# Final attention units: split of softmax-sum work between engines, placement of score-maxima passes, tensor-engine warm-up, and two wait points

A Trainium2 kernel in raw Bass, reviewed for correctness before it was run.

## The reference

~~~python
import numpy as np
import jax
import jax.numpy as jnp
def _softmax(x, axis=-1):
    return jax.nn.softmax(x, axis=axis)
def _gelu(x):
    return jax.nn.gelu(x, approximate=True)
def _silu(x):
    return jax.nn.silu(x)
def _sigmoid(x):
    return jax.nn.sigmoid(x)
def _layernorm(x, axis=-1, eps=1e-05):
    m = jnp.mean(x, axis=axis, keepdims=True)
    v = jnp.var(x, axis=axis, keepdims=True)
    return (x - m) / jnp.sqrt(v + eps)
def _scatter_add(tgt, idx, src, axis=0):
    return tgt.at[idx].add(src)
def _segment_sum(src, seg, n):
    return jax.ops.segment_sum(src, seg, n)
kernel_name = 'mk_sandwich_d1_jaxref_r4_e679bc'
def setup_inputs(seed: int=0):
    np.random.seed(seed)
    _w = jnp.asarray
    def _L0_attn_setup():
        import jax, jax.numpy as jnp
        import numpy as np
        HIDDEN = 512
        N_HEADS = 16
        HEAD_DIM = HIDDEN // N_HEADS
        BATCH = 2
        SEQ = 512
        key = jax.random.key(seed)
        ks = jax.random.split(key, 9)
        std = HIDDEN ** (-0.5)
        inp = {'hidden_states': jax.random.normal(ks[0], (BATCH, SEQ, HIDDEN), dtype=jnp.float32), 'q_w': jax.random.normal(ks[1], (HIDDEN, HIDDEN), dtype=jnp.float32) * std, 'k_w': jax.random.normal(ks[2], (HIDDEN, HIDDEN), dtype=jnp.float32) * std, 'v_w': jax.random.normal(ks[3], (HIDDEN, HIDDEN), dtype=jnp.float32) * std, 'o_w': jax.random.normal(ks[4], (HIDDEN, HIDDEN), dtype=jnp.float32) * std, 'q_b': jnp.zeros((HIDDEN,), dtype=jnp.float32), 'k_b': jnp.zeros((HIDDEN,), dtype=jnp.float32), 'v_b': jnp.zeros((HIDDEN,), dtype=jnp.float32), 'o_b': jnp.zeros((HIDDEN,), dtype=jnp.float32)}
        return inp
    _L0_attn_in = _L0_attn_setup()
    def _L0_ffn_setup():
        import jax, jax.numpy as jnp
        import numpy as np
        HIDDEN = 512
        INTER = 2048
        BATCH, LOCAL_SEQ = (2, 1024)
        key = jax.random.key(seed)
        k1, k2, k3 = jax.random.split(key, 3)
        h_shard = jax.random.normal(k1, (BATCH, LOCAL_SEQ, HIDDEN), dtype=jnp.float32)
        w_gate_up = jax.random.normal(k2, (2 * INTER, HIDDEN), dtype=jnp.float32) * 0.02
        w_down = jax.random.normal(k3, (HIDDEN, INTER), dtype=jnp.float32) * 0.02
        return {'h_shard': h_shard, 'w_gate_up': w_gate_up, 'w_down': w_down}
    _L0_ffn_in = _L0_ffn_setup()
    _d = {'L0_attn_hidden_states': _L0_attn_in['hidden_states'], 'L0_attn_q_w': _L0_attn_in['q_w'], 'L0_attn_k_w': _L0_attn_in['k_w'], 'L0_attn_v_w': _L0_attn_in['v_w'], 'L0_attn_o_w': _L0_attn_in['o_w'], 'L0_attn_q_b': _L0_attn_in['q_b'], 'L0_attn_k_b': _L0_attn_in['k_b'], 'L0_attn_v_b': _L0_attn_in['v_b'], 'L0_attn_o_b': _L0_attn_in['o_b'], 'L0_ffn_w_gate_up': _L0_ffn_in['w_gate_up'], 'L0_ffn_w_down': _L0_ffn_in['w_down']}
    _x0 = _d['L0_attn_hidden_states']
    _d['L0_attn_hidden_states'] = jax.random.normal(jax.random.fold_in(jax.random.key(seed), 1), (2, 1024, 512), dtype=_x0.dtype)
    del _x0
    return _d
def reference(L0_attn_hidden_states, L0_attn_q_w, L0_attn_k_w, L0_attn_v_w, L0_attn_o_w, L0_attn_q_b, L0_attn_k_b, L0_attn_v_b, L0_attn_o_b, L0_ffn_w_gate_up, L0_ffn_w_down):
    def _L0_attn_ref(hidden_states, q_w, k_w, v_w, o_w, q_b, k_b, v_b, o_b):
        import jax, jax.numpy as jnp
        import numpy as np
        HIDDEN = 512
        N_HEADS = 16
        HEAD_DIM = HIDDEN // N_HEADS
        BATCH = 2
        SEQ = 512
        b, s, _ = hidden_states.shape
        def proj(w, bias):
            y = hidden_states @ w.T + bias
            return y.reshape(b, s, N_HEADS, HEAD_DIM).transpose(0, 2, 1, 3)
        q = proj(q_w, q_b)
        k = proj(k_w, k_b)
        v = proj(v_w, v_b)
        scale = 1.0 / jnp.sqrt(jnp.float32(HEAD_DIM))
        scores = jnp.einsum('bhqd,bhkd->bhqk', q, k) * scale
        qi = jnp.arange(s)[:, None]
        ki = jnp.arange(s)[None, :]
        scores = jnp.where(ki > qi, -jnp.inf, scores)
        attn = jax.nn.softmax(scores.astype(jnp.float32), axis=-1).astype(q.dtype)
        out = jnp.einsum('bhqk,bhkd->bhqd', attn, v)
        out = out.transpose(0, 2, 1, 3).reshape(b, s, HIDDEN)
        return out @ o_w.T + o_b
    def _L0_ffn_ref(h_shard, w_gate_up, w_down):
        import jax, jax.numpy as jnp
        import numpy as np
        HIDDEN = 512
        INTER = 2048
        BATCH, LOCAL_SEQ = (2, 1024)
        batch, local_seq, hidden = h_shard.shape
        gate_up = jnp.einsum('bsh,oh->bso', h_shard, w_gate_up)
        gate, up = jnp.split(gate_up, 2, axis=-1)
        h = jax.nn.silu(gate) * up
        out = jnp.einsum('bsi,hi->bsh', h, w_down)
        return out
    x = L0_attn_hidden_states
    x = x + _layernorm(_L0_attn_ref(_layernorm(x, axis=-1), L0_attn_q_w, L0_attn_k_w, L0_attn_v_w, L0_attn_o_w, L0_attn_q_b, L0_attn_k_b, L0_attn_v_b, L0_attn_o_b), axis=-1)
    x = x + _layernorm(_L0_ffn_ref(_layernorm(x, axis=-1), L0_ffn_w_gate_up, L0_ffn_w_down), axis=-1)
    return x
_drawn_inputs = setup_inputs
def setup_inputs(seed=0):
    import zlib
    import numpy as np
    out = dict(_drawn_inputs(seed))
    spreads = {'L0_attn_q_b': (0.0, 0.1),
     'L0_attn_k_b': (0.0, 0.1),
     'L0_attn_v_b': (0.0, 0.1),
     'L0_attn_o_b': (0.0, 0.1)}
    factors = {}
    for name, (base, spread) in spreads.items():
        noise = np.random.default_rng([zlib.crc32(name.encode()), seed]).standard_normal(out[name].shape)
        drawn = base * np.exp(spread * noise) if base else spread * noise
        out[name] = jnp.asarray(drawn.astype(out[name].dtype))
    for name, factor in factors.items():
        out[name] = (out[name] * factor).astype(out[name].dtype)
    return out
~~~

## The kernel before

This version passed the check below.

Parts that the change does not touch are left out, as marked.

~~~python
import concourse.bass as bass
from concourse import mybir
from contextlib import ExitStack
import numpy as np
F32 = mybir.dt.float32
F32R = mybir.dt.float32r
BF16 = mybir.dt.bfloat16
ALU = mybir.AluOpType
ACT = mybir.ActivationFunctionType
P = 128
BATCH, SEQ, HID = 2, 1024, 512
HEADS, HD = 16, 32
INTER = 2048
KT = HID // P
TT = SEQ // P
CH = 512
NCH = SEQ // CH
UNITS = HEADS // 2
QK_ROWS = 3 * HD
ROWS = QK_ROWS + 2
SCALE = float(1.0 / np.sqrt(np.float32(HD)))
MASKED = -1.0e30
EPS = 1e-5
RING = 4
X_SLOTS = 5
DMA = 16
CHUNKS = INTER // P
BLK = 512
BLOCKS = BATCH * SEQ // BLK
BT = BLK // P
GU = 2 * P
SETS = 2
BUSY = 2 * P
BUSY_AT_TILE = {1: 7, 2: 7, 3: 7, TT + 15: 3}
HALF = P * TT // SETS
SET = ((0, 3, 4, 7), (1, 2, 5, 6))
FOUR = (slice(0, 4, 3), slice(1, 3))
ROUNDS = [
# ... lines 39 to 48 left out
NR = len(ROUNDS)
assert all(sum(n for _, _, n in pieces) * P == CH for pieces in ROUNDS)
assert sum(n for pieces in ROUNDS for _, _, n in pieces) == TT * (TT + 1) // 2
DIAGONALS = [sum(kt == t for kt, t, _ in pieces) for pieces in ROUNDS]
FIRST = (0, 3)
LAST_OF_Q0, LAST_OF_K0 = 2, 6
EARLY_VALUES, LATE_VALUES = (0, 1, 3, 2, 4), (5, 6, 7, 8)
RINGED = [r for r in range(NR) if r not in FIRST]
P_SLOTS = 4
ADDED_AFTER = {0: 1, 1: 3, 3: 4, 4: 4, 2: 5, 5: 6, 6: 7, 7: 8, 8: 10}
NADD = 10
MAXES = [(0, 2, 1), (0, 3, 1), (1, 3, 1), (1, 2, 1), (1, 1, 1), (0, 0, 1), (0, 1, 1), (1, 0, 1),
         (1, 4, 2), (0, 5, 2), (1, 5, 2), (1, 6, 2), (0, 4, 2), (0, 6, 2), (0, 7, 2), (1, 7, 2)]
assert sorted(m[:2] for m in MAXES) == [(h, t) for h in range(2) for t in range(TT)]
MAX_OFF = [sum(m[2] for m in MAXES[:n]) for n in range(len(MAXES))]
BANKS_MAX = sum(m[2] for m in MAXES)
BANKS_OF_LAST = MAXES[-1][2]
NEEDS_REST = TT
EARLY = 6
SPLIT_K = 2
STACK_DMAS = 6
ALL_UNITS = BATCH * UNITS
HI_OF_PARTS = (0, 4, 6)
LAG_X = 3
START = [("X", 0), ("X", 1), ("X", 2), ("X", 3), ("V", 0), ("X", 4), ("X", 5), ("P", (0, 0)), ("X", 6), ("X", 7), ("V", 1), ("P", (0, 1)),
# ... lines 74 to 76 left out
AFTER_MAXIMA, AFTER_ROWS = 6, 7
WIDE_VALUES = (5, AFTER_MAXIMA, AFTER_ROWS)
# ... lines 79 to 84 left out
START_AT = {item: sum(banks_of(*before) for before in START[:n]) for n, item in enumerate(START)}
START_USES = sum(banks_of(*item) for item in START)
assert all(START_AT[item] % RING + banks_of(*item) <= RING for item in START if item[0] == "M")
REST_TILES = {1: (0, 1), 2: (2, 3), 3: (4, 5), 4: (6, 7)}
REST_AFTER = 12
SUM_BANKS = 2
V_STEPS = (-1, -1, -1, 2, 4, 6, 8, 9)
LAG_T = (3, 3)
EARLY_CHUNKS, PARKED = 4, 2
STD = 5
PAIR1 = CHUNKS + STD
ALL_GU = PAIR1 + CHUNKS
B_SEQ = [("D", 13), ("D", 14), ("D", 15), ("D", 5), ("G", 0), ("D", 6), ("D", 7), ("G", 1), ("D", 0), ("D", 8), ("G", 2), ("D", 1), ("D", 9),
         ("G", 3), ("D", 2), ("D", 10), ("G", 4), ("D", 3), ("D", 11), ("D", 12), ("W", 0), ("D", 4)]
B_DOWNS = [c for kind, c in B_SEQ if kind == "D"]
assert sorted(B_DOWNS) == list(range(CHUNKS))
PAIR_RING = ((4, 6, 5, 7), (0, 2, 1, 3))
OUT_BANKS = ((0, 1, 2, 3), PAIR_RING[0], (4, 5, 6, 7), PAIR_RING[1])
S1, S2, S3, S4 = range(4)
T1, T3, T2, T4 = range(4)
T_STEPS = 8
T_MADE = {T1: 3, T3: 5, T2: 6, T4: 8}
T_HI_AFTER = {("D", 1): (0,), ("D", 9): (1,), ("D", 2): (2,), ("D", 10): (3,)}
T_REST_AFTER = {("D", 1): (0,), ("D", 9): (1,), ("D", 2): (2,), ("D", 10): (3,)}
T_STEPS_AFTER = {("D", 5): (0,), ("D", 6): (1, 2), ("D", 7): (3,), ("D", 8): (4, 5, 6, 7)}
PER_PAIR, SUMS = 7, 7
B_SLOTS = 4
WHOLE = ((0, 0, KT), (1, 0, KT))
AFTER_TILE = {("O", 0): (0, ((1, KT // 2, KT),)), ("O", 3): (1, WHOLE), ("O", 7): (2, ((0, 0, KT // 2),)), ("T", 4): (2, ((0, KT // 2, KT), (1, 0, KT))), ("T", 5): (3, ((0, 0, KT),)), ("T", 6): (3, ((1, 0, KT // 2),)),
              ("T", 7): (3, ((1, KT // 2, KT),))}
MID = [("V", t) for t, _s in enumerate(V_STEPS) if _s < 0]
END = []
# ... lines 117 to 124 left out
BEFORE_SUMS = 2
BETWEEN = {("V", 2): (0,), ("T", 4): (1, 2), ("V", 6): (3,)}
def has_sums(g):
    return g >= 0 and g % UNITS > 0
def row_uses(g):
    if g == UNITS:
        return 0
    return NCH + (banks_of("V", AFTER_ROWS) if g == 0 else 0)
def use_body(g):
    use = START_USES
    for before in range(g):
        use += row_uses(before) + (BANKS_MAX if before + 1 < ALL_UNITS else 0) + SUM_BANKS * has_sums(before) + len(REST_TILES.get(before, ()))
        if before % UNITS == UNITS - 1:
            use += NCH + SUM_BANKS + len(MID)
    return use
def maxima_ahead_of_sums(g):
    return 2 if g + 2 == ALL_UNITS else EARLY
def summed_by_pe(g):
    return {ALL_UNITS - 3: (7, 8), ALL_UNITS - 2: (7, 8), ALL_UNITS - 1: (7, 8)}.get(g, ())
def adds_ahead_of_pe(g):
    return NADD * g + (7 if summed_by_pe(g) else NADD)
def use_of_max(g, n):
    if g == 0:
        return START_AT["M", n]
    rest = len(REST_TILES.get(g - 1, ())) if n >= REST_AFTER else 0
    return use_body(g - 1) + row_uses(g - 1) + MAX_OFF[n] + (SUM_BANKS * has_sums(g - 1) if n >= maxima_ahead_of_sums(g - 1) else 0) + rest
def use_of_rest(g, t):
    return use_of_max(g + 1, REST_AFTER) - len(REST_TILES[g]) + REST_TILES[g].index(t)
def use_of_rows(g):
    return USE_MID - NCH if g == UNITS else use_body(g)
def use_of_sums(g):
    if g % UNITS < UNITS - 1:
        return use_body(g + 1) + NCH + (MAX_OFF[maxima_ahead_of_sums(g + 1)] if g + 2 < ALL_UNITS else 0)
    if g + 1 < ALL_UNITS:
        return USE_MID + BEFORE_SUMS
    return use_body(g) + NCH + SUM_BANKS
USE_MID = use_body(UNITS) - SUM_BANKS - len(MID)
USE_END = use_of_sums(ALL_UNITS - 1) + 2
USES = USE_END + len(END)
assert use_body(0) % 2 == 0
def late_of(g, c):
    return 1 if g == 1 else 2 + NCH * (g - 2) + c
def use_of_p(g, c):
    return START_AT["P", (g, c)]
def use_of_xt(e):
    return START_AT["X", e]
def use_of(kind, b, t):
    if kind == "V" and b == 0:
        return START_USES + NCH if t == AFTER_ROWS else START_AT["V", t]
    if kind == "V" or b == 0:
        n = MID.index((kind, t))
# ... lines 176 to 186 left out
def added(g, r):
    return NADD * g + ADDED_AFTER[r]
NORMS = TT + 2 * BATCH * TT
ROOTS = TT + 1 + BATCH * (TT + 1)
# ... lines 191 to 206 left out
def build(nc, x, qk_w, v_w, o_w, v_b, o_b, gu_w, dn_w, x1_dram, out):
    ctx = ExitStack()
    with ctx:
        def sb(stack, name, shape, dt=F32):
            return stack.enter_context(nc.sbuf_tensor(name, shape, dt))
        def sem(name):
            return ctx.enter_context(nc.semaphore(name))
# ... lines 214 to 222 left out
        with att:
            q_stack = sb(att, "q_stack", [P, 2, 2, SEQ], F32R)
            k_stack = sb(att, "k_stack", [P, 2, 2, SEQ], F32R)
            st_hi = sb(att, "st_hi", [P, NCH, CH], F32R)
            st_lo = sb(att, "st_lo", [P, NCH, CH], F32R)
            qk_raw = sb(att, "qk_raw", [P, KT * P])
            qk_hi = sb(att, "qk_hi", [P, 2, KT, P], F32R)
# ... lines 230 to 304 left out
        ps = ctx.enter_context(nc.psum_tensor("ps", [P, 8, CH], F32))
        ps_cols = ps.rearrange("p b c -> p (b c)")
        ST_BANK, ACC_BANK, LATE_BANK = RING, RING + 2, RING + 3
# ... lines 308 to 311 left out
        G_BANK, U_BANK = 4, 6
# ... lines 313 to 324 left out
        T_WHOLE = {0: (T1, 0, 0), 1: (T3, 0, 1), 3: (T2, 1, 1), 6: (T4, 1, 0)}
        T_LESS = {2: (T1, T3, T1, 2), 4: (T3, T2, T3, 4), 5: (T2, T2, T1, 5), 7: (T4, T4, T2, 7)}
# ... lines 327 to 411 left out
        def _(sp):
# ... lines 413 to 467 left out
            def residual(b, extra):
                sp.wait_ge(p_used, 2 * UNITS * (b + 1))
                sp.wait_ge(p_added, NADD * UNITS * (b + 1))
                if b + 1 < BATCH:
                    sp.wait_ge(m_loaded, DMA * (UNITS + 1))
# ... lines 473 to 589 left out
        def _(pool):
# ... lines 591 to 618 left out
            def add_up(g):
                def slot(r):
                    return p_ring[ring_slot(g, r)]
                pool.wait_ge(p_ready, scored(g, 0, 1))
                if g:
                    pool.wait_ge(bank_full, use_of_sums(g - 1) + SUM_BANKS)
                nc.gpsimd.tensor_copy(p_sum[:, :, 0:P], firsts[:, 0, :, 0:P]).then_inc(p_added, 1)
                pool.wait_ge(p_ready, scored(g, 1, 1))
                nc.gpsimd.tensor_tensor(p_sum[:, :, P:CH], firsts[:, 0, :, P:CH], slot(1)[:, :, 0:3 * P], ALU.add).then_inc(p_added, 1)
                pool.wait_ge(p_added, NADD * g + 2)
                nc.gpsimd.tensor_tensor(p_sum[:, :, 3 * P:CH], p_sum[:, :, 3 * P:CH], slot(1)[:, :, 3 * P:CH], ALU.add).then_inc(p_added, 1)
                if UNITS <= g < ALL_UNITS - 2:
                    of_tokens(g - UNITS)
                pool.wait_ge(p_ready, scored(g, 4, 1))
                nc.gpsimd.tensor_tensor(p_sum[:, :, CH:SEQ], firsts[:, 1], slot(4), ALU.add).then_inc(p_added, 1)
                pool.wait_ge(p_added, NADD * g + 4)
                ends = p_sum.rearrange("p h (a n) -> p h a n", n=CH)[:, :, :, 2 * P:CH]
                nc.gpsimd.tensor_tensor(ends, ends, slot(2).rearrange("p h (a n) -> p h a n", n=2 * P), ALU.add).then_inc(p_added, 1)
                for r in (5, 6) if summed_by_pe(g) else (5, 6, 7):
                    pool.wait_ge(p_ready, scored(g, r, 1))
                    pool.wait_ge(p_added, NADD * g + r)
                    nc.gpsimd.tensor_tensor(p_sum[:, :, CH:SEQ], p_sum[:, :, CH:SEQ], slot(r), ALU.add).then_inc(p_added, 1)
                if summed_by_pe(g):
                    return
                pool.wait_ge(p_ready, scored(g, 8, 1))
                pool.wait_ge(p_added, NADD * g + 8)
                nc.gpsimd.tensor_tensor(p_sum[:, :, 5 * P:SEQ], p_sum[:, :, 5 * P:SEQ], slot(8)[:, :, 0:3 * P], ALU.add).then_inc(p_added, 1)
                pool.wait_ge(p_added, NADD * g + 9)
                nc.gpsimd.tensor_tensor(p_sum[:, :, 7 * P:SEQ], p_sum[:, :, 7 * P:SEQ], slot(8)[:, :, 3 * P:CH], ALU.add).then_inc(p_added, 1)
            def split_attn(b, k):
                pool.wait_ge(bank_free, use_of_sums(b * UNITS + 2 * k + 1) + 2)
                split(xt_hi[:, b, k, :], xt_lo[:, b, k, :], attn[:, k, :], attn_split)
            def gu_rest(n):
                s = n % 2
# ... lines 653 to 700 left out
                if n == 0:
                    qk_rest(1)
                    pool.wait_ge(rest_summed, TT)
                    nc.gpsimd.tensor_scalar(rest_less[:, :], rest_sum[:, :], -1.0 / HID, None, ALU.mult).then_inc(rest_centre, 1)
                    qk_rest(2)
            for b in range(BATCH):
                for u in range(UNITS):
                    g = b * UNITS + u
                    if b + 1 < BATCH and u >= UNITS - 2:
                        k = u - (UNITS - 2)
                        pool.wait_ge(attn_part_hi, k + 1)
                        nc.gpsimd.tensor_tensor(xt_lo[:, b, k, :], attn[:, k, :], xt_hi[:, b, k, :].bitcast(F32), ALU.subtract).then_inc(attn_split, 1)
                    if g + 1 == ALL_UNITS:
                        pool.wait_ge(bank_full, use_of_sums(g - 1) + SUM_BANKS)
                        gu_rest(0)
                        pool.wait_ge(p_added, NADD * ALL_UNITS)
                        gu_rest(1)
                        of_tokens(T_STEPS - 2)
                    if g + 3 < ALL_UNITS:
                        qk_rest(g + 3)
                    if g + 1 < ALL_UNITS:
                        add_up(g)
                if b + 1 < BATCH:
                    split_attn(b, KT - 2)
                for t in range(TT):
                    e = b * TT + t
                    n = TT + e
                    pool.wait_ge(x_loaded[n % X_SLOTS], DMA * (n // X_SLOTS + 1))
                    pool.wait_ge(y_ready, e + 1)
                    if e >= 2:
                        pool.wait_ge(x1_stored[e % 2], DMA * (e // 2))
# ... lines 732 to 808 left out
        def _(act):
# ... lines 810 to 812 left out
            def hi_of_xt(b, t, use):
                act.wait_ge(bank_full, use + 1)
                nc.scalar.activation(xt_hi[:, b, :, t * P:(t + 1) * P], ps[:, use % RING].rearrange("p (k c) -> p k c", k=KT),
                                     ACT.Copy).then_inc(xt_hi_ready, 1)
            def hi_of_proj(g, c, use=None):
# ... lines 818 to 864 left out
            def exps(g, r):
                if r in FIRST:
                    if g:
                        act.wait_ge(p_used, used(g - 1, r))
                        act.wait_ge(p_added, added(g - 1, r + 1))
                    to = firsts[:, FIRST.index(r)]
                else:
                    before = ring_before(g, r)
                    if before is not None:
                        act.wait_ge(p_used, used(*before))
                        act.wait_ge(p_added, added(*before))
                    to = p_ring[ring_slot(g, r)]
                for h in range(2):
                    act.wait_ge(score_full, scored(g, r, h))
                    nc.scalar.activation(to[:, h], ps[:, score_bank(g, r, h)], ACT.Exp, scale=SCALE).then_inc(p_ready, 1)
            def copy_acc(g):
                act.wait_ge(p_used, 2 * (g + 1))
                if g:
                    act.wait_ge(bank_free, use_of_sums(g - 1) + SUM_BANKS)
                nc.scalar.activation(outs[:, :], ps[:, ACC_BANK], ACT.Copy).then_inc(acc_read, 1)
            def hi_of_attn(b, c):
                g = (b + 1) * UNITS - 1
# ... lines 887 to 1156 left out
        def _(vec):
# ... lines 1158 to 1178 left out
            def lo_of_xt(b, t, use):
                tiles_lo[0] += 1
                vec.wait_ge(xt_hi_ready, tiles_lo[0])
                cols = slice(t * P, (t + 1) * P)
                nc.vector.tensor_tensor(xt_lo[:, b, :, cols], ps[:, use % RING].rearrange("p (k c) -> p k c", k=KT),
                                        xt_hi[:, b, :, cols].bitcast(F32), ALU.subtract).then_inc(bank_free, 1)
            def lo_of_proj(g, c, use=None):
                vec.wait_ge(st_hi_ready, NCH * g + c + 1)
                bank, free = (LATE_BANK, late_free) if use is None else (use % RING, bank_free)
                nc.vector.scalar_tensor_tensor(st_lo[:, c, :], ps[:, bank], qk_bias[:, g % UNITS:g % UNITS + 1], st_hi[:, c, :].bitcast(F32),
                                               ALU.add, ALU.subtract).then_inc(free, 1)
            def values(b, t):
                use = use_of("V", b, t)
                vec.wait_ge(bank_full, use + 1)
                if b and t == 0:
                    vec.wait_ge(p_used, 2 * UNITS * b)
                nc.vector.tensor_tensor(v[:, t, :], ps[:, use % RING], v_bias[:, :], ALU.add).then_inc(bank_free, 1 if b else banks_of("V", t))
            def maxima(g, tiles):
                for n in tiles:
                    h, t, banks = MAXES[n]
                    first = use_of_max(g, n)
                    vec.wait_ge(bank_full, first + banks)
                    scores = ps_cols[:, first % RING * CH:first % RING * CH + (t + 1) * P]
                    nc.vector.tensor_tensor_reduce(out=scores, in0=scores, in1=mask_q[:, SEQ - (t + 1) * P:], scale=1.0, scalar=MASKED,
                                                   op0=ALU.add, op1=ALU.max, accum_out=m_full[:, t, h:h + 1]).then_inc(bank_free, banks)
            def negated(g):
                use = use_of_rows(g)
                vec.wait_ge(bank_free, use if g else use_of_max(0, len(MAXES) - 1) + BANKS_OF_LAST)
                negative = ps[:, use % RING, 0:2 * TT].rearrange("p (h t) -> p h t", h=2)
                m_hi, m_lo = (m_cols[:, n * 2 * TT:(n + 1) * 2 * TT].rearrange("p (h t) -> p h t", h=2) for n in range(2))
                m = m_full.rearrange("p t h -> p h t")
                nc.vector.tensor_scalar(negative.bitcast(F32R), m, -1.0, None, ALU.mult).then_inc(dve_unit, 1)
                vec.wait_ge(dve_unit, g + 1)
                nc.vector.tensor_copy(m_hi, negative).then_inc(m_ready, 1)
                nc.vector.scalar_tensor_tensor(m_lo, m, -1.0, negative, ALU.mult, ALU.subtract).then_inc(m_ready, 1)
            def max_rows(g):
                use = use_of_rows(g)
                vec.wait_ge(bank_full, use + NCH)
                if g:
                    vec.wait_ge(m_loaded, DMA * g)
                nc.vector.tensor_copy(m_rows, ps[0:2 * 2 * TT, use % RING, 0:P]).then_inc(m_copied, 1)
                vec.wait_ge(m_copied, g + 1)
                vec.sem_inc(bank_free, NCH)
            def normalise(g, c):
                use, w = use_of_sums(g), HALF // NCH
                cols = slice(c * w, (c + 1) * w) if c is not None else slice(0, HALF)
                fours = slice(c, c + 1) if c is not None else slice(0, NCH)
                vec.wait_ge(bank_full, use + SUM_BANKS)
                sums = ps[:, use % RING, cols]
                columns = ps[:, (use + 1) % RING, cols]
                vec.wait_ge(bank_free, use)
                blocks = w // HD if c is not None else HALF // HD
                step(nc.vector.transpose(columns, sums))
                step(nc.vector.reciprocal(inverse[:, 0:blocks], columns.rearrange("p (b r) -> p b r", r=HD)[:, :, 0]))
                step(nc.vector.transpose(sums, inverse[:, 0:blocks].unsqueeze(2).broadcast_to([P, blocks, HD])))
                to = attn[(g % 2) * 2 * HD:(g % 2 + 1) * 2 * HD, g % UNITS // 2].rearrange("p (a f n) -> p a f n", f=4, n=P)
                vec.wait_ge(acc_read, g + 1)
                for half in range(SETS):
                    part = slice(half * 2 * HD, (half + 1) * 2 * HD)
                    done = nc.vector.tensor_tensor(to[:, fours, FOUR[half]], outs[part, cols].rearrange("p (a f n) -> p a f n", f=2, n=P),
                                                   ps[part, use % RING, cols].rearrange("p (a f n) -> p a f n", f=2, n=P), ALU.mult)
                if c == 0:
                    done.then_inc(half_normalised, 1)
                else:
                    done.then_inc(bank_free, SUM_BANKS)
            def add_up(g):
                def slot(r):
                    return p_ring[ring_slot(g, r)]
                vec.wait_ge(p_ready, scored(g, 0, 1))
                nc.vector.tensor_copy(p_sum[:, :, 0:P], firsts[:, 0, :, 0:P]).then_inc(p_added, 1)
                vec.wait_ge(p_ready, scored(g, 1, 1))
                nc.vector.tensor_tensor(p_sum[:, :, P:CH], firsts[:, 0, :, P:CH], slot(1)[:, :, 0:3 * P], ALU.add).then_inc(p_added, 1)
                vec.wait_ge(p_added, NADD * g + 2)
                nc.vector.tensor_tensor(p_sum[:, :, 3 * P:CH], p_sum[:, :, 3 * P:CH], slot(1)[:, :, 3 * P:CH], ALU.add).then_inc(p_added, 1)
                vec.wait_ge(p_ready, scored(g, 4, 1))
                nc.vector.tensor_tensor(p_sum[:, :, CH:SEQ], firsts[:, 1], slot(4), ALU.add).then_inc(p_added, 1)
                vec.wait_ge(p_added, NADD * g + 4)
                ends = p_sum.rearrange("p h (a n) -> p h a n", n=CH)[:, :, :, 2 * P:CH]
                nc.vector.tensor_tensor(ends, ends, slot(2).rearrange("p h (a n) -> p h a n", n=2 * P), ALU.add).then_inc(p_added, 1)
                for r in (5, 6):
                    vec.wait_ge(p_ready, scored(g, r, 1))
                    vec.wait_ge(p_added, NADD * g + r)
                    nc.vector.tensor_tensor(p_sum[:, :, CH:SEQ], p_sum[:, :, CH:SEQ], slot(r), ALU.add).then_inc(p_added, 1)
            def lo_of_attn(b, c):
                vec.wait_ge(attn_hi_ready, NCH * b + c + 1)
                cols = slice(c * CH, (c + 1) * CH)
                nc.vector.tensor_tensor(xt_lo[:, b, KT - 1, cols], attn[:, KT - 1, cols], xt_hi[:, b, KT - 1, cols].bitcast(F32),
                                        ALU.subtract).then_inc(attn_last_split, 1)
            def lo_of_part(b, k):
                vec.wait_ge(attn_part_hi, (KT - 1) * b + k)
                nc.vector.tensor_tensor(xt_lo[:, b, k, :], attn[:, k, :], xt_hi[:, b, k, :].bitcast(F32), ALU.subtract).then_inc(attn_split, 1)
            def body(g):
# ... lines 1271 to 1277 left out
                if g == 0:
                    scales_of_rest()
                    values(0, AFTER_ROWS)
                if not ahead:
                    for k in range(KT - 2):
                        lo_of_part(BATCH - 1, k)
                if ahead:
                    maxima(g + 1, range(maxima_ahead_of_sums(g)))
                if projected and g != UNITS:
                    lo_of_proj(g + 2, 0)
                if not ahead:
                    normalise(g - 1, None)
                    add_up(g)
# ... lines 1291 to 1295 left out
                if projected:
                    lo_of_proj(g + 2, 1)
                for t in REST_TILES.get(g, ()):
                    lo_of_xt(1, t, use_of_rest(g, t))
                if ahead:
# ... lines 1301 to 1316 left out
            def residual(b):
# ... lines 1318 to 1320 left out
                for t in range(TT + lag):
                    e, e1 = b * TT + t, b * TT + t - 1
                    first, second = t < TT, 1 <= t <= TT
                    if first:
                        use = use_of("O", b, t)
                        vec.wait_ge(bank_full, use + 1)
                        if t == 0:
                            vec.wait_ge(o_bias_loaded, DMA * (b + 1))
                        nc.vector.tensor_tensor(y[:, e % 2, :], ps[:, use % RING], o_bias, ALU.add).then_inc(bank_free, 1)
                    if b + 1 == BATCH and t == TT + 2:
                        hidden(0)
# ... lines 1332 to 1532 left out
        def _(pe):
            def three(dst, hi, lo, r_hi, r_lo, start, stop):
                nc.tensor.matmul(dst, hi, r_hi, start=start, stop=False)
                nc.tensor.matmul(dst, hi, r_lo, start=False, stop=False)
                return nc.tensor.matmul(dst, lo, r_hi, start=False, stop=stop)
            def keep_busy(bank, turns):
                for _ in range(turns):
                    nc.tensor.matmul(ps[:, bank, 0:BUSY], ident_bf[:, :], mask_q[:, 0:BUSY], start=True, stop=True)
            def ring(use):
                if use >= RING:
                    pe.wait_ge(bank_free, use - RING + 1)
                return ps[:, use % RING]
            def transpose_x(n, use):
# ... lines 1546 to 1581 left out
            def first_pass(g, n):
# ... lines 1583 to 1589 left out
                for half in range(banks):
                    bank = ps[:, (use + half) % RING]
                    width = min(CH, (t + 1) * P - half * CH)
                    last = nc.tensor.matmul(bank[:, 0:width], q_stack[0:QK_ROWS, s, h, t * P:(t + 1) * P],
                                            k_stack[0:QK_ROWS, s, h, half * CH:half * CH + width], start=True, stop=True)
                last.then_inc(bank_full, banks)
            def transpose_maxima(g):
                pe.wait_ge(m_ready, 2 * (g + 1))
                use = use_of_rows(g)
                ring(use + NCH - 1)
                nc.tensor.matmul(ps[0:2 * 2 * TT, use % RING, 0:P], m_cols[:, :], ident_r[:, :], start=True, stop=True).then_inc(bank_full, NCH)
            def scores(g, r):
                s = g % 2
                if r == 0:
                    pe.wait_ge(m_loaded, DMA * (g + 1))
                for h in range(2):
# ... lines 1606 to 1612 left out
                    for kt, t, n in ROUNDS[r]:
                        if kt == t:
                            diagonals.append(at_col)
                        last = nc.tensor.matmul(bank[:, at_col:at_col + n * P], k_stack[0:ROWS, s, h, kt * P:(kt + 1) * P],
                                                q_stack[0:ROWS, s, h, t * P:(t + n) * P], start=at_col == 0, stop=not DIAGONALS[r])
                        at_col += n * P
                    if len(diagonals) == 1:
# ... lines 1620 to 1625 left out
            def by_round(g, r, bank, left, start, stop):
                p = firsts[:, FIRST.index(r)] if r in FIRST else p_ring[ring_slot(g, r)]
                at_tile = 0
                for kt, t, n in ROUNDS[r]:
                    for half in range(SETS):
                        mine = [q for q in range(t, t + n) if q in SET[half]]
                        if not mine:
                            continue
                        j, jn = SET[half].index(mine[0]), len(mine)
# ... lines 1635 to 1642 left out
            def values(g, rounds):
                u = g % UNITS
                if rounds[0] == 0:
                    if u == 0:
                        pe.wait_ge(bank_free, use_of("V", g // UNITS, TT - 1) + 1)
                    if g:
                        pe.wait_ge(acc_read, g)
                pe.wait_ge(p_ready, scored(g, max(rounds), 1))
                for r in rounds:
# ... lines 1652 to 1654 left out
            def sums_of_round(g, r, start=False, stop=False):
                pe.wait_ge(p_ready, scored(g, r, 1))
                return by_round(g, r, use_of_sums(g) % RING, lambda kt, h: ones[:, :], start, stop)
            def sums_of_added(g, fours, start, stop):
                pe.wait_ge(p_added, adds_ahead_of_pe(g))
                cols = slice(fours.start * 2 * P, fours.stop * 2 * P)
                for half in range(SETS):
                    for h in range(2):
                        rows = slice((half * 2 + h) * HD, (half * 2 + h + 1) * HD)
                        moving = p_sum[:, h].rearrange("p (a f n) -> p a f n", f=4, n=P)[:, fours, FOUR[half]]
                        last = nc.tensor.matmul(ps[rows, use_of_sums(g) % RING, cols], ones[:, :], moving, start=start, stop=stop)
                return last
            def total(g):
                ring(use_of_sums(g))
                rounds = summed_by_pe(g)
                if rounds:
                    sums_of_added(g, slice(1, 2), True, False)
                    for r in rounds:
                        last = sums_of_round(g, r)
                    last.then_inc(p_added, NADD * (g + 1) - adds_ahead_of_pe(g))
                sums_of_added(g, slice(0, 1 if rounds else 2), not rounds, True).then_inc(bank_full, SUM_BANKS)
            def body(g):
                ahead, projected = g + 1 < ALL_UNITS, g + 2 < ALL_UNITS
                def maxima_of_next(*tiles):
                    for n in tiles if ahead else ():
                        first_pass(g + 1, n)
                def project_next(c, *ks):
                    if projected:
                        project(g + 2, c, ks)
                if g and g != UNITS:
                    project_next(0, 0, 1, 2)
                if projected and g != UNITS:
                    transpose_maxima(g)
                if g == 0:
                    values_of(AFTER_ROWS)
                if not ahead:
                    transpose_maxima(g)
                if has_sums(g):
                    values(g - 1, LATE_VALUES)
                if not projected:
                    pe.wait_ge(late_free, late_of(ALL_UNITS - 1, 1))
                if not ahead:
                    keep_busy(LATE_BANK, 3)
                    total(g - 1)
                elif not projected:
                    keep_busy(LATE_BANK, 4)
                    transpose_maxima(g)
                    keep_busy(LATE_BANK, 4)
                    maxima_of_next(0, 1)
                    total(g - 1)
                    keep_busy(LATE_BANK, 4)
                if g == UNITS:
                    scores(g, 0)
                    maxima_of_next(0, 1, 2)
                    scores(g, 1)
                    project_next(1, 0)
                    maxima_of_next(3)
                    scores(g, 2)
                    project_next(1, 1)
                    maxima_of_next(4, 5, 6)
                elif projected:
                    maxima_of_next(0)
                    project_next(0, 3)
                    maxima_of_next(1, 2)
                    scores(g, 0)
                    maxima_of_next(3, 4, 5)
                    scores(g, 1)
                else:
                    scores(g, 0)
                    maxima_of_next(2, 3)
                    scores(g, 1)
                    maxima_of_next(4, 5)
                if has_sums(g) and projected:
                    if g == 1:
                        pe.wait_ge(vo_split, 2 * KT)
                    total(g - 1)
                if not projected and ahead:
                    scores(g, 2)
                    maxima_of_next(6)
                    values(g, (0,))
                    scores(g, 3)
                    maxima_of_next(7)
                    values(g, (1,))
                    maxima_of_next(8)
                    scores(g, 4)
                    maxima_of_next(9)
                    values(g, (3,))
                    maxima_of_next(10)
                    scores(g, 5)
                    values(g, (2,))
                    maxima_of_next(11)
                    values(g, (4,))
                    maxima_of_next(12)
                    scores(g, 6)
                    maxima_of_next(13)
                    scores(g, 7)
                    maxima_of_next(14, 15)
                    scores(g, 8)
                    return
                if not ahead:
                    scores(g, 2)
                    scores(g, 3)
                    values(g, (0, 1))
                    scores(g, 4)
                    scores(g, 5)
                    values(g, (3, 2, 4))
                    scores(g, 6)
                    scores(g, 7)
                    values(g, (5, 6))
                    scores(g, 8)
                    ring(use_of_sums(g))
                    sums_of_added(g, slice(1, 2), True, False)
                    sums_of_added(g, slice(0, 1), False, False)
                    sums_of_round(g, 7).then_inc(p_added, NADD * (g + 1) - adds_ahead_of_pe(g))
                    values(g, (7,))
                    sums_of_round(g, 8, stop=True).then_inc(bank_full, SUM_BANKS)
                    values(g, (8,))
                    return
                if g != UNITS:
                    maxima_of_next(6)
                    scores(g, 2)
                    project_next(1, 0, 1)
                maxima_of_next(7)
                scores(g, 3)
                project_next(1, 2)
                maxima_of_next(8)
                scores(g, 4)
                maxima_of_next(9)
                project_next(1, 3)
                maxima_of_next(10)
                scores(g, 5)
                maxima_of_next(11)
                values(g, EARLY_VALUES[:3])
                for t in REST_TILES.get(g, ()):
                    transpose_rest(t, use_of_rest(g, t))
                values(g, EARLY_VALUES[3:])
                scores(g, 6)
                maxima_of_next(12, 13)
                scores(g, 7)
                maxima_of_next(14)
                scores(g, 8)
                maxima_of_next(15)
            def values_of(t):
                pe.wait_ge(bank_free, use_of_xt(t) + 1)
                tokens_by_weights(0, t, vw_hi, vw_lo, use_of("V", 0, t), banks_of("V", t))
            def residual(b, order, extra):
                for n, (kind, t) in enumerate(order):
                    if kind == "V":
                        tokens_by_weights(b + 1, t, vw_hi, vw_lo, use_of("V", b + 1, t))
                    elif kind == "O":
                        if t == 0:
                            pe.wait_ge(attn_split, (KT - 1) * (b + 1))
                        if t % (TT // NCH) == 0:
                            pe.wait_ge(attn_last_split, NCH * b + t // (TT // NCH) + 1)
                        tokens_by_weights(b, t, ow_hi, ow_lo, use_of("O", b, t))
                    else:
                        transpose_x(TT + b * TT + t, use_of("T", b, t))
                    extra(kind, t)
            def gate_and_up(n, pieces=WHOLE):
# ... lines 1814 to 1822 left out
                for part, k0, k1 in pieces:
                    bank = (0, 2)[part] if blk else (G_BANK, U_BANK)[part]
                    if n == 0 and part:
                        pe.wait_ge(acc_read, ALL_UNITS)
                    for k in range(k0, k1):
                        w = slice(k * GU + part * P, k * GU + (part + 1) * P)
# ... lines 1829 to 1831 left out
            def down(n, first=False, final=False):
                m, banks = down_of(n), OUT_BANKS[down_of(n) // CHUNKS]
                if n == 0:
                    pe.wait_ge(bank_free, USES - (USES - 1 - banks[0]) % RING)
                    keep_busy(banks[0], 10)
                pe.wait_ge(h_ready, n + 1)
                pe.wait_ge(dn_split, m + 1)
                if first and m:
                    pe.wait_ge(acc_out, 2 * BT)
                for t in range(BT):
                    if n == 0:
                        pe.wait_ge(bank_free, USES - (USES - 1 - banks[t]) % RING)
                    cols = slice(t * P, (t + 1) * P)
                    last = three(ps[:, banks[t]], h_hi[:, n % 2, cols], h_lo[:, n % 2, cols], dn_hi[:, m % 2], dn_lo[:, m % 2], first, final)
# ... lines 1846 to 1862 left out
            def pair_products(n):
# ... lines 1864 to 1880 left out
                product(ring[0], of_a(0), of_x(0, 0))
                if not begins:
                    pe.wait_ge(pair_sum, SUMS * c - 6)
                product(ring[1], of_s(S2), of_t(T2))
                pe.wait_ge(h_ready, n)
                product(ring[2], of_s(S3), of_t(T3))
                if not begins:
                    pe.wait_ge(b_ready, c)
                product(ring[3], of_s(S1), of_t(T1))
# ... lines 1890 to 1917 left out
            for kind, t in START:
# ... lines 1919 to 1922 left out
                elif kind == "P":
                    pe.wait_ge(bank_free, use_of_xt((t[1] + 1) * TT // NCH - 1) + 1)
                    project(t[0], t[1], range(KT), use_of_p(*t))
                elif kind == "M":
# ... lines 1927 to 1973 left out
def kernel(**inputs):
# ... lines 1975 to 1996 left out
    args = [nc.dram_tensor(k, v.shape, _mybir.dt.from_np(v.dtype), kind="ExternalInput").ap() for k, v in arrays.items()]
    x1 = nc.dram_tensor("x1_dram", (BATCH * SEQ, HID), _mybir.dt.float32, kind="Internal").ap()
    out = nc.dram_tensor("out", (BATCH * SEQ, HID), _mybir.dt.float32, kind="ExternalOutput").ap()
# ... lines 2000 to 2003 left out
~~~

## The change

The change trims idle time around the last attention units. For unit 14 the tensor engine also sums round 6, which takes one add off GpSimd, and the semaphore arithmetic is generalised with `min(summed_by_pe(g), default=NADD)`. First-pass score products of the next unit are interleaved more evenly with the value products in units 8 and 14, and six filler matmuls keep the tensor engine warm before the last unit's maxima are transposed. GpSimd's second weight split now starts once the first half of the last attention block is split, and `normalise` takes its `acc_read` wait before its transposes.

~~~diff
--- before.py
+++ after.py
@@ -139,11 +139,11 @@
     return use
 def maxima_ahead_of_sums(g):
     return 2 if g + 2 == ALL_UNITS else EARLY
 def summed_by_pe(g):
-    return {ALL_UNITS - 3: (7, 8), ALL_UNITS - 2: (7, 8), ALL_UNITS - 1: (7, 8)}.get(g, ())
+    return {ALL_UNITS - 3: (7, 8), ALL_UNITS - 2: (6, 7, 8), ALL_UNITS - 1: (7, 8)}.get(g, ())
 def adds_ahead_of_pe(g):
-    return NADD * g + (7 if summed_by_pe(g) else NADD)
+    return NADD * g + min(summed_by_pe(g), default=NADD)
 def use_of_max(g, n):
     if g == 0:
         return START_AT["M", n]
     rest = len(REST_TILES.get(g - 1, ())) if n >= REST_AFTER else 0
@@ -633,9 +633,9 @@
                 nc.gpsimd.tensor_tensor(p_sum[:, :, CH:SEQ], firsts[:, 1], slot(4), ALU.add).then_inc(p_added, 1)
                 pool.wait_ge(p_added, NADD * g + 4)
                 ends = p_sum.rearrange("p h (a n) -> p h a n", n=CH)[:, :, :, 2 * P:CH]
                 nc.gpsimd.tensor_tensor(ends, ends, slot(2).rearrange("p h (a n) -> p h a n", n=2 * P), ALU.add).then_inc(p_added, 1)
-                for r in (5, 6) if summed_by_pe(g) else (5, 6, 7):
+                for r in [r for r in (5, 6, 7) if r not in summed_by_pe(g)]:
                     pool.wait_ge(p_ready, scored(g, r, 1))
                     pool.wait_ge(p_added, NADD * g + r)
                     nc.gpsimd.tensor_tensor(p_sum[:, :, CH:SEQ], p_sum[:, :, CH:SEQ], slot(r), ALU.add).then_inc(p_added, 1)
                 if summed_by_pe(g):
@@ -712,9 +712,9 @@
                         nc.gpsimd.tensor_tensor(xt_lo[:, b, k, :], attn[:, k, :], xt_hi[:, b, k, :].bitcast(F32), ALU.subtract).then_inc(attn_split, 1)
                     if g + 1 == ALL_UNITS:
                         pool.wait_ge(bank_full, use_of_sums(g - 1) + SUM_BANKS)
                         gu_rest(0)
-                        pool.wait_ge(p_added, NADD * ALL_UNITS)
+                        pool.wait_ge(attn_last_split, NCH * (BATCH - 1) + 1)
                         gu_rest(1)
                         of_tokens(T_STEPS - 2)
                     if g + 3 < ALL_UNITS:
                         qk_rest(g + 3)
@@ -1223,17 +1223,20 @@
                 use, w = use_of_sums(g), HALF // NCH
                 cols = slice(c * w, (c + 1) * w) if c is not None else slice(0, HALF)
                 fours = slice(c, c + 1) if c is not None else slice(0, NCH)
                 vec.wait_ge(bank_full, use + SUM_BANKS)
+                if g + 1 < ALL_UNITS:
+                    vec.wait_ge(acc_read, g + 1)
                 sums = ps[:, use % RING, cols]
                 columns = ps[:, (use + 1) % RING, cols]
                 vec.wait_ge(bank_free, use)
                 blocks = w // HD if c is not None else HALF // HD
                 step(nc.vector.transpose(columns, sums))
                 step(nc.vector.reciprocal(inverse[:, 0:blocks], columns.rearrange("p (b r) -> p b r", r=HD)[:, :, 0]))
                 step(nc.vector.transpose(sums, inverse[:, 0:blocks].unsqueeze(2).broadcast_to([P, blocks, HD])))
                 to = attn[(g % 2) * 2 * HD:(g % 2 + 1) * 2 * HD, g % UNITS // 2].rearrange("p (a f n) -> p a f n", f=4, n=P)
-                vec.wait_ge(acc_read, g + 1)
+                if g + 1 == ALL_UNITS:
+                    vec.wait_ge(acc_read, g + 1)
                 for half in range(SETS):
                     part = slice(half * 2 * HD, (half + 1) * 2 * HD)
                     done = nc.vector.tensor_tensor(to[:, fours, FOUR[half]], outs[part, cols].rearrange("p (a f n) -> p a f n", f=2, n=P),
                                                    ps[part, use % RING, cols].rearrange("p (a f n) -> p a f n", f=2, n=P), ALU.mult)
@@ -1687,8 +1690,10 @@
                     transpose_maxima(g)
                 if g == 0:
                     values_of(AFTER_ROWS)
                 if not ahead:
+                    ring(use_of_rows(g) + NCH - 1)
+                    keep_busy(use_of_rows(g) % RING, 6)
                     transpose_maxima(g)
                 if has_sums(g):
                     values(g - 1, LATE_VALUES)
                 if not projected:
@@ -1740,17 +1745,18 @@
                     maxima_of_next(9)
                     values(g, (3,))
                     maxima_of_next(10)
                     scores(g, 5)
+                    maxima_of_next(11)
                     values(g, (2,))
-                    maxima_of_next(11)
+                    maxima_of_next(12)
                     values(g, (4,))
-                    maxima_of_next(12)
                     scores(g, 6)
                     maxima_of_next(13)
                     scores(g, 7)
-                    maxima_of_next(14, 15)
+                    maxima_of_next(14)
                     scores(g, 8)
+                    maxima_of_next(15)
                     return
                 if not ahead:
                     scores(g, 2)
                     scores(g, 3)
@@ -1786,11 +1792,16 @@
                 maxima_of_next(11)
                 values(g, EARLY_VALUES[:3])
                 for t in REST_TILES.get(g, ()):
                     transpose_rest(t, use_of_rest(g, t))
+                if g == UNITS:
+                    maxima_of_next(12)
                 values(g, EARLY_VALUES[3:])
+                if g == UNITS:
+                    maxima_of_next(13)
                 scores(g, 6)
-                maxima_of_next(12, 13)
+                if g != UNITS:
+                    maxima_of_next(12, 13)
                 scores(g, 7)
                 maxima_of_next(14)
                 scores(g, 8)
                 maxima_of_next(15)
~~~

## The check

The check is the build for the chip, then a run in the instruction-level simulator with its race detector on. The run must end, and the outputs must be finite and agree with the reference within bounds. The ways it can end:

A. it passes
B. a data race: two accesses to the same memory (SBUF, PSUM or DRAM) that nothing orders, a PSUM bank conflict among them
C. a semaphore race: a wait that different increments can meet, or an increment or clear that is not ordered with a wait and can change what the wait sees
D. deadlock or hang: instructions wait on each other for ever, whether the build finds the cycle, the simulator stops, or the run times out
E. NaN or inf turns up in an output or on the way
F. wrong values: finite, but they differ from the reference by more than the check allows
G. a read of memory that was never written or still holds another tile's data, or an access out of bounds
H. the build refuses the kernel: no space, an operand or instruction that the hardware rules do not allow, or a check of the builder such as low-precision accumulation
I. the chip stops the program with an error

## The review, before the run

**Filler matmuls ahead of `transpose_maxima(15)` (least trusted).** PE now runs `ring(use_of_rows(g) + NCH - 1)` and then `keep_busy(use_of_rows(g) % RING, 6)`. The second call writes `ps[:, bank, 0:BUSY]`, which is columns 0..255 of all 128 partitions. With U = `use_of_rows(15)` = `use_body(15)`, the ring call waits for `bank_free >= U+1-4+1 = U-2`.

VectorE's `negated(15)` uses the same bank as scratch. `negative = ps[:, use % RING, 0:2 * TT]` has the same `use`, so it covers columns 0..15 of bank U%4. It is written by `tensor_scalar(negative.bitcast(F32R), ...)`, then read by the `m_hi` copy and by the `m_lo` op.

What orders the two?
- `BANKS_MAX` is 24 and `MAX_OFF[15]` is 22, so `use_of_max(15, 15)` is U-2. The last maximum owns uses U-2 and U-1.
- PE's wait for U-2 therefore only shows that maximum 14 has been freed. It does not show that `negated(15)` has run.
- `negated(15)` waits for `bank_free >= U`, which VectorE itself raises in `maxima`. That needs `bank_full >= U`, which `first_pass(15, 15)` raises at the end of PE's body(14), before the fillers.
- The fillers carry no `then_inc`. The next PE increment is the `bank_full` of `transpose_maxima(15)`, and PE issues it only after `pe.wait_ge(m_ready, 2 * (g + 1))`, so after `negated(15)`.

No path leads from the fillers to VectorE's write, and none from VectorE's reads to the fillers. Previously the first PE write to this bank came after the `m_ready` wait.

In time, six 256-column matmuls take about 0.64 µs warm or 1.28 µs cold. VectorE's last 1024-column reduction takes about 1.1 µs. The values may survive, but only by timing. The Trainium skill's PSUM page says that two engines on one bank and quadrant are not arbitrated and must be guarded by semaphores.

The other fillers in the attention body use `LATE_BANK`, after `pe.wait_ge(late_free, ...)`. No VectorE scratch is shown there.

**`p_added` for unit 14.** GpSimd's list is now `[5]`, so it stops at 140+6. `adds_ahead_of_pe(14)` is 146, and PE adds 150-146 = 4 after rounds 6, 7 and 8. Units 13 and 15 keep 7+3, and all others keep 10. VectorE's `add_up(15)` increments come after `normalise(14, None)`, whose `bank_full` follows PE's +4. Safe.

**Slot reuse of `p_ring`.** Assuming the hidden slot helper follows `RINGED` order with four slots, round 2 of unit 15 reuses the slot of (14, 6) and waits for 147. That value now comes from `total(14)`, which PE issues before `scores(15, 2)`. There is no cycle, and the slot is not overwritten early.

**PSUM sums of unit 14.** Round 6 covers query tiles 4..7, as the old add into `p_sum[:, :, CH:SEQ]` shows. Its matmuls accumulate on columns opened by `sums_of_added(g, slice(1, 2), True, False)`. Safe.

**GpSimd's new wait.** `attn_last_split >= 3` comes from `lo_of_attn(1, 0)`. That follows the normalisation of unit 15, so it follows every sum matmul of unit 15 and is later than the old condition. Nothing shown on that path needs `gu_rest(1)` or `of_tokens(6)`. Safe.

**`acc_read` moved in `normalise`.** `copy_acc(g)` needs `p_used` and the bank release of unit g-1, and nothing from unit g's transposes. There is no new cycle. The last unit keeps its old place.

**Maxima order.** PE still issues 0..15 in ascending order for units 9 and 15, which matches VectorE. In unit 8 the tiles 12 and 13 come once each through the two `g == UNITS` branches, and the later pair is skipped. In unit 14 the tiles 11..15 each appear once. `scores(14, 8)` does not need maximum 15. Safe.

**Shapes and numerics.** The filler shape is the one already in use. Moving one add from GpSimd to PE changes rounding only.

Chances: A 0.09, B 0.84, C 0.02, D 0.02, E 0.005, F 0.015, G 0.004, H 0.004, I 0.002.

Forecast: B

## The result

The version failed with a data race.

~~~text
PsumBankConflict: PSUM bank conflict (core 0): DVE WRITE(ps) and the earlier PE WRITE(ps) both use PSUM bank 0, partitions 0-31, and nothing orders them: the earlier instruction is PE instruction #2448 and engine DVE is only synchronized with PE instructions through #2442. Two engines may not access one 2048-byte PSUM bank within the same 32-partition quadrant at the same time, reads included and whether or not their bytes overlap (here partitions 0-127 on PE and 0-127 on DVE): the bank is one single-ported RAM per partition and the hardware does not arbitrate. On trn2 the NEFF runs to completion and NRT reports TRAINIUM_NC_ERROR_TYPE_PSUM_COLLISION (NRT_EXEC_COMPLETED_WITH_ERR, code 1004), a colliding read can return corrupted data and a colliding Activation or DVE write is mostly dropped; measured for every pairing of a PE write, an Activation read or write and a DVE read or write in one block, clean across quadrants and across banks. Order the two with a semaphore wait, or put them on different banks. (neuron-cc's scheduler fences such pairs, in a pass concourse does not run; Tile serializes the accesses to each PSUM bank.)
Prior Instruction I-9752 :  PE Matmult out=[dt.float32@ps_set:[[4096, 128], [1, 256]]] in=[dt.bfloat16@mask_q_set:[[1024, 128], [1, 256]], dt.bfloat16@ident_bf_set:[[128, 128], [1, 128]]] start_tensor_calc=True stop_tensor_calc=True tile_size=(128, 128) tile_position=(0, 0) 
Current Instruction I-5190 : DVE TensorScalarPtr wait:S[bank_free]>=496 out=[dt.float32r@ps_set:[[4096, 128], [1, 16]]] in=[dt.float32@m_full_set:[[16, 128], [1, 2], [2, 8]], -1] op0=AluOpType.mult reverse0=False op1=AluOpType.bypass reverse1=False apply_transpose=False is_tensor_scalar_addr=False is_scalar_tensor_tensor=False is_tensor_tensor_scan=False negate_second_output=False  update:S[dve_unit]++1
~~~

## The repair

A later version passed the same check. Against the failing version:

~~~diff
--- before.py
+++ after.py
@@ -1686,19 +1686,19 @@
                         project(g + 2, c, ks)
                 if g and g != UNITS:
                     project_next(0, 0, 1, 2)
                 if projected and g != UNITS:
                     transpose_maxima(g)
                 if g == 0:
                     values_of(AFTER_ROWS)
                 if not ahead:
                     ring(use_of_rows(g) + NCH - 1)
-                    keep_busy(use_of_rows(g) % RING, 6)
+                    keep_busy((use_of_rows(g) + 1) % RING, 6)
                     transpose_maxima(g)
                 if has_sums(g):
                     values(g - 1, LATE_VALUES)
                 if not projected:
                     pe.wait_ge(late_free, late_of(ALL_UNITS - 1, 1))
                 if not ahead:
                     keep_busy(LATE_BANK, 3)
                     total(g - 1)
                 elif not projected:
~~~

## Why

**The fault.** The change adds two lines before the last unit's transpose of maxima:

`ring(use_of_rows(g) + NCH - 1)`
`keep_busy(use_of_rows(g) % RING, 6)`

`keep_busy` writes `ps[:, bank, 0:BUSY]`, which is 256 columns of all 128 partitions. VectorE already uses the same bank as scratch. In `negated(g)`, `negative = ps[:, use % RING, 0:2 * TT]` has `use = use_of_rows(g)`. The `tensor_scalar` writes it, and the `m_hi` copy and the `m_lo` operation then read it.

**The numbers.** The reported DVE instruction waits `S[bank_free]>=496`. In `negated` that wait is on `use`, so `use_of_rows(15)` is 496 and its bank is 496 % 4 = 0, the bank in the message.

- `use_of_max(15, 14)` is 492, so maximum 14 has uses 492 and 493, in banks 0 and 1.
- Maximum 15 has uses 494 and 495, in banks 2 and 3.
- PE's ring call names use 497 and waits for `bank_free >= 494`. That shows only that VectorE has finished maximum 14.
- `negated(15)` waits for 496, a count that VectorE itself raises after maximum 15.

The last PE event VectorE has seen is therefore the `bank_full` increment of maximum 15's products, issued before the fillers. The fillers carry no `then_inc`. PE's next wait on VectorE is `pe.wait_ge(m_ready, 2 * (g + 1))`, after the fillers.

So PE may write bank 0 while VectorE writes or reads it, and no semaphore orders the two. In the version before, PE's first write to this bank for these uses was the transpose itself, behind the `m_ready` wait.

**The message.** The earlier instruction is a matmul of `mask_q` by `ident_bf` with 256 output columns, which is a `keep_busy` turn. The current one multiplies `m_full` by -1 into 16 float32r columns, which is the `tensor_scalar` of `negated`. DVE is synchronised with PE through #2442 and the conflict names #2448. The gap of six fits the six fillers, with #2442 as the last product of maximum 15; that numbering is inferred.

**The repair.** It changes one line: the bank becomes `(use_of_rows(g) + 1) % RING`, which is bank 1. This is a cure.

- Bank 1's previous user was maximum 14, through use 493. The existing ring wait for 494 already orders VectorE's access to it before the fillers.
- `transpose_maxima(15)` and `max_rows(15)` both use bank 0, so use 497 is reserved but not touched by the code shown.
- `use_of_sums(14)` is 498, in banks 2 and 3. `use_of_sums(15)` is 500, in banks 0 and 1.
- The next VectorE access to bank 1 in the code shown is `columns` in `normalise` for unit 15. It waits for `bank_full >= use + SUM_BANKS`, which PE raises after the fillers in its own program order.

The repair leaves the rest of the change in place, and that version passed: the PE sum of round 6, the new `p_added` arithmetic, the two moved waits and the reordered maxima. None of them caused the failure.

**Not settled.** The report says that nothing orders the two accesses. It does not say whether they overlapped in time, or what the outputs would have been.

## On a chip

It can do harm on a chip: if a filler matmul overlaps VectorE's write or reads in bank 0, the run ends with status 1004, the write may be mostly dropped and the reads may be wrong, which could corrupt the negated maxima of the last unit. This rests on the tool message and on the Trainium skill's page "PSUM — Partial Sum Buffer", which says that the hardware does not arbitrate a bank and quadrant between engines. Whether the two would overlap in a given run is not shown.

## The review in hindsight

The review was right, and it named the pair of instructions that the tool reported. The deciding step was to ask what the new ring wait proves: "PE's wait for U-2 therefore only shows that maximum 14 has been freed. It does not show that `negated(15)` has run."

It then checked both directions. VectorE's last view of PE is the `bank_full` of the final maximum, issued before the fillers, and "The fillers carry no `then_inc`." The arithmetic it used puts `use_of_max(15, 15)` at U-2, and the reported wait gives U as 496.

It also looked past the ring's own accounting and found that VectorE uses the bank of `use_of_rows` as scratch before PE's transpose reaches it. The other parts of the change, which it called safe, stayed in the version that passed.

## What to carry to other kernels

Filler matmuls are real PSUM writes: before adding them, list every access of another engine to the chosen bank, scratch use included, and for each find the wait that puts it before the fillers or the later increment that puts it after them. A ring count shows only that an older use was freed; it does not show that another engine has finished, or even begun, scratch work in the slot that comes next. Where another engine's access must come after an instruction that raises no semaphore, look for a later increment in that instruction's stream, check that the other engine waits for it, and check that it shows completion: an increment on a trailing nop, with no covering wait or drain before it, does not. Disjoint or harmless bytes do not help, because the rule goes by bank and quadrant.
